# A change to a kernel

A Trainium2 kernel in raw Bass. Each change is traced through the code before it is run; then its result is given, and at the end why.

## The inputs

From the reference program:

~~~python
kernel_name = 'mk_gnn_resnorm_d1_gnn_r8_0c96a6'
_drawn_inputs = setup_inputs
def setup_inputs(seed: int=0):
    np.random.seed(seed)
    _w = jnp.asarray
    def _rec_inputs():
        import jax
        import jax.numpy as jnp
        _gk = jax.random.key(seed)
        x = -0.0006008 + 1.001 * jax.random.normal(jax.random.fold_in(_gk, 1), (6250, 128), jnp.float32)
        src = jax.random.randint(jax.random.fold_in(_gk, 2), (200000,), 0, 6250, jnp.int32)
        dst = jax.random.randint(jax.random.fold_in(_gk, 3), (200000,), 0, 6250, jnp.int32)
        _o = jnp.argsort(dst, stable=True)
        src = src[_o]
        dst = dst[_o]
        edge_type_65 = jax.random.randint(jax.random.fold_in(_gk, 12), (200000,), 0, 65, jnp.int32)
        return (x, src, dst, edge_type_65)
    x, src, dst, edge_type_65 = _rec_inputs()
    def _L0_gnn_setup():
        import jax, jax.numpy as jnp
        import numpy as np
        EPS = 1e-05
        key = jax.random.key(seed)
        ks = jax.random.split(key, 10)
        N, E, F_IN, F_OUT, R = (2500, 80000, 128, 128, 65)
        x = jax.random.normal(ks[0], (N, F_IN), dtype=jnp.float32)
        edge_index = jax.random.randint(ks[1], (2, E), 0, N, dtype=jnp.int64)
        edge_type = jax.random.randint(ks[2], (E,), 0, R, dtype=jnp.int64)
        s = 1.0 / np.sqrt(F_IN)
        W_rel = jax.random.normal(ks[3], (R, F_IN, F_OUT), dtype=jnp.float32) * s
        W_root = jax.random.normal(ks[4], (F_IN, F_OUT), dtype=jnp.float32) * s
        bias = jax.random.normal(ks[5], (F_OUT,), dtype=jnp.float32) * s
        W_res = jax.random.normal(ks[6], (F_IN, F_OUT), dtype=jnp.float32) * s
        b_res = jax.random.normal(ks[7], (F_OUT,), dtype=jnp.float32) * s
        gamma = jnp.ones((F_OUT,), dtype=jnp.float32)
        beta = jnp.zeros((F_OUT,), dtype=jnp.float32)
        return {'x': x, 'edge_index': edge_index, 'edge_type': edge_type, 'W_rel': W_rel, 'W_root': W_root, 'bias': bias, 'W_res': W_res, 'b_res': b_res, 'gamma': gamma, 'beta': beta}
    _L0_gnn_all = _L0_gnn_setup()
    _L0_gnn_in = {k: v for k, v in _L0_gnn_all.items() if k in ('W_rel', 'W_root', 'bias', 'W_res', 'b_res', 'gamma', 'beta')}
    del _L0_gnn_all
    return {'x': x, 'src': src, 'dst': dst, 'edge_type_65': edge_type_65, 'L0_gnn_W_rel': _L0_gnn_in['W_rel'], 'L0_gnn_W_root': _L0_gnn_in['W_root'], 'L0_gnn_bias': _L0_gnn_in['bias'], 'L0_gnn_W_res': _L0_gnn_in['W_res'], 'L0_gnn_b_res': _L0_gnn_in['b_res'], 'L0_gnn_gamma': _L0_gnn_in['gamma'], 'L0_gnn_beta': _L0_gnn_in['beta']}
def setup_inputs(seed=0):
    import zlib
    import numpy as np
    out = dict(_drawn_inputs(seed))
    spreads = {'L0_gnn_gamma': (1.0, 0.2), 'L0_gnn_beta': (0.0, 0.1)}
    factors = {}
    for name, (base, spread) in spreads.items():
        noise = np.random.default_rng([zlib.crc32(name.encode()), seed]).standard_normal(out[name].shape)
        drawn = base * np.exp(spread * noise) if base else spread * noise
        out[name] = jnp.asarray(drawn.astype(out[name].dtype))
    for name, factor in factors.items():
        out[name] = (out[name] * factor).astype(out[name].dtype)
    return out
~~~

## The kernel

This version passes the check below. Parts that the changes do not touch are left out, as marked.

~~~python
from contextlib import ExitStack
import concourse.bass as bass
from concourse import mybir
import numpy as np
F32 = mybir.dt.float32
F32R = mybir.dt.float32r
BF16 = mybir.dt.bfloat16
F16 = mybir.dt.float16
I32 = mybir.dt.int32
ALU = mybir.AluOpType
ACT = mybir.ActivationFunctionType
AX = mybir.AxisListType
ENG = mybir.EngineType
P = 128
GC = 32
TC = 128
SLOTS = 6
WIN = 138
# ... lines 19 to 29 stand in the diff
DVE_READ = 36
DVE_SEG = 40
DVE_CMP = 76
DVE_SUM = 94
DVE_W = 96
WARM = 20
DROWS = 3
PE_ROWS = 108
DVE_COLS = 114
PE_OFFS = 116
# ... lines 40 to 45 left out
def gnn(nc, x, src, dst, et, w_rel, w_root, bias, w_res, b_res, gamma, beta, out):
    N, F = x.shape
    E = src.shape[0]
    R = w_rel.shape[0]
    assert F == P and w_rel.shape[1] == P and w_rel.shape[2] == P
    NCH = ceil_div(E, P)
    ELAST = E - (NCH - 1) * P
    G = ceil_div(NCH, GC)
    NPAIR = G
    NTL = ceil_div(NCH, TC)
    NR = NCH - (NTL - 1) * TC
    GT = TC // GC
    GLAST = ceil_div(NR, GC)
    assert NTL >= 2 and NPAIR >= 3 and 0 < ELAST < P
    W6 = SLOTS * R
    OW = (SLOTS + 1) * R + 1
    GN = WIN + SLOTS
    PREG = GN * R
    XT = N // P
    NREM = N - XT * P
    assert XT % 4 == 0 and 0 < NREM
    XPIECE = XT // 4
    NROOT = XT // 4 + 1
    AGG = 1024 + (XT + 1) * 3 * F
# ... lines 70 to 83 left out
    NB = NT // BG
    assert NB * BG == NT and NB > 3
    BNC = 250
    assert N % BNC == 0
    EARLY = N // BNC - 1
    LAST_G = NPAIR - 1
    xtab = nc.dram_tensor("xtab", (N, 2 * F), F32, kind="Internal").ap()
    hinit = nc.dram_tensor("hinit", (P, N), F32, kind="Internal").ap()
    def last_of_group(c):
        return c % GC == GC - 1 or c == NCH - 1
# ... lines 94 to 100 stand in the diff
        def pb(name, shape, dt):
            return ctx.enter_context(nc.psum_tensor(name, shape, dt))
        def sem(name):
            return ctx.enter_context(nc.semaphore(name))
        wsb = sb("wsb", [P, R * F], F32)
        agg = sb("agg", [P, AGG], F32)
        H = sb("H", [P, N + WIN], F32)
        xg = [sb(f"xg{s}", [P, 2 * F], F32R) for s in range(RING)]
        onehot = [sb(f"onehot{s}", [P, OW], F32R) for s in range(NOH)]
        srcr = sb("srcr", [P, P], I32)
# ... lines 111 to 120 left out
        srcf = sb("srcf", [P, P], F32)
# ... lines 122 to 126 left out
        vT = [sb(f"vT{s}", [P, TC], F32) for s in range(2)]
        segT = [sb(f"segT{s}", [P, TC], F32) for s in range(2)]
        srcT = [sb(f"srcT{s}", [P, TC], I32) for s in range(2)]
        offrow = [sb(f"offrow{s}", [1, TC], I32) for s in range(2)]
        brow = sb("brow", [1, NTL * GT], I32)
        lastg = sb("lastg", [P, NTL * GT], F32)
        NFL = 2 * NTL + NTL * GT
# ... lines 134 to 138 left out
        wsum = sb("wsum", [P, F], F32)
        wroot = sb("wroot", [P, F], F32)
        wres = sb("wres", [P, F], F32)
# ... lines 142 to 152 left out
        NS = 3
        lst = sb("lst", [P, NS, BG, 6], F32)
        lmv = sb("lmv", [P, NS, BG, 2], F32)
        lrs = sb("lrs", [P, NS, 4, BG], F32)
        (B_BIAS, B_RES, GAM, BET, BSUM, BAD, MV, STD, SCL, SHF) = (0, 1, 2, 3, 4, 5, 6, 8, 9, 10)
        (T_B, T_NEXT, T_B65, T_LAST, T_BG, T_OFF, T_LASTG, T_OFF2, T_RISE) = range(9)
        XST = (XT + 1) * 2 * F
        XS0 = 512
        XN0 = XS0 + XST
        XN1 = XN0 + (XT + 1) * F
        assert XS0 + 3 * XPIECE * 2 * F >= PREG and XN0 >= PREG and XN1 + 512 == AGG >= 2 * PREG
        pieces = agg[:, XS0:XN0].rearrange("p (t f) -> p t f", f=2 * F)
        stage = agg[:, XS0:XN0].bitcast(F32R).rearrange("p (t f) -> p t f", f=2 * F)
# ... lines 166 to 172 stand in the diff
        oo = [agg[:, PREG + (NT + s * BG) * P:PREG + (NT + (s + 1) * BG) * P].rearrange("p (t f) -> p t f", f=F)
              for s in range(2)]
        assert (NT + 2 * BG) * P <= PREG
        gdst = agg[:, 0:GK].bitcast(I32)
        get = agg[:, GK:2 * GK].bitcast(I32)
        gkeys = agg[:, 2 * GK:3 * GK]
        gjunk = agg[:, 3 * GK:4 * GK]
        assert 4 * GK <= PREG
        gint = srcr[:, 0:3]
        gcol = tcol
        gkey = tcol[:, 4:5]
        gcnt = prod[:, 0:NGK + 1]
        grel = segr[:, 0:R]
        gdl = srcf[:, 0:NBLK]
# ... lines 187 to 201 left out
        TURN_PAIR = PE_ROWS // GC
        tally = tb[CNT_PAIR % 2]
        turn = tb[TURN_PAIR % 2]
        assert TC % (4 * GC) == 0 and SB % 8 == 0
        assert DVE_CMP > PE_CMP and DVE_CMP % GC > 10 and DVE_SUM // GC == CNT_PAIR
        assert PE_CMP + 2 * NCMP <= DVE_SUM and DVE_OFFS // GC == TURN_PAIR and PE_ROWS % GC > 10
        def pair_of_count(t):
            return (t - 1) * TC // GC + CNT_PAIR
        def pair_of_turn(t):
            return (t - 1) * TC // GC + TURN_PAIR
# ... lines 212 to 217 stand in the diff
        consts = sem("consts")
        hi_rdy = sem("hi_rdy")
        lo_rdy = sem("lo_rdy")
        tab_out = sem("tab_out")
        tab_rest = sem("tab_rest")
# ... lines 223 to 230 stand in the diff
        cmp_used = sem("cmp_used")
        count_rdy = sem("count_rdy")
        raw_free = sem("raw_free")
        turn_ps = sem("turn_ps")
        colsT_rdy = sem("colsT_rdy")
        offc_rdy = sem("offc_rdy")
        off_ps = sem("off_ps")
        offs_rdy = sem("offs_rdy")
        oh_rdy = sem("oh_rdy")
        gath = [sem(f"gath{s}") for s in range(RING)]
        agg_ps = sem("agg_ps")
# ... lines 242 to 305 left out
        def registers(ap, engine, hi):
            return nc.values_load_multi_w_load_instructions(
                ap, engines=[engine], min_val=0, max_val=hi, skip_runtime_bounds_check_because=CLAMPED)[1]
        def both_paths(eng, fast, general):
            eng.wait_ge(flag_rdy, 1)
            bad = eng.value_load(flag[0:1, 0:1], min_val=0, max_val=P)
            with eng.If(bad == 0):
                fast()
            with eng.Else():
                general()
        def each_chunk(eng, one_chunk):
            with eng.Fori(0, NCH - 1) as i:
# ... lines 318 to 325 stand in the diff
        @block.sync
        def _(sp):
            def load_rows(t):
                a, n = t * TC * P, TC * P
# ... lines 330 to 338 stand in the diff
                            sp.dma_start(tile[1:TC, 0:P], rows(vec, HALO, n - HALO)).then_inc(rows_in, 16)
                        else:
                            sp.dma_start(tile[:, 0:P], rows(vec, a - HALO, a - HALO + n)).then_inc(rows_in, 16)
                        sp.dma_start(tile[:, P:HW], rows(vec, a + HALO, a + HALO + n)).then_inc(rows_in, 16)
                    return
                m = NR - 1
                b = a + m * P
                sp.dma_start(srcr[0:m, :], rows(src, a, b)).then_inc(rows_in, 16)
                sp.dma_start(srcr[m:m + 1, 0:ELAST], src[b:E].rearrange("(a e) -> a e", a=1)).then_inc(rows_in, 16)
                for tile, vec in ((dsth, dst), (eth, et)):
# ... lines 349 to 355 stand in the diff
                sp.dma_start(xnat[:, lo:hi, :], x[0:XT * P, :].rearrange("(p t) f -> p t f", t=XT)[:, lo:hi, :]
                             ).then_inc(x_in[q], 16)
            sp.wait_ge(cleared, 4)
            sp.dma_start(xnat[0:NREM, XT, :], x[XT * P:N, :]).then_inc(x_in[4], 16)
            sp.dma_start(wroot[:], w_root).then_inc(wroot_in, 16)
            sp.dma_start(wres[:], w_res).then_inc(wroot_in, 16)
            for c, a in ((B_BIAS, bias), (B_RES, b_res), (GAM, gamma), (BET, beta)):
                sp.dma_start(col(c), colvec(a)).then_inc(small_in, 16)
            for q in range(5):
                sp.wait_ge(lo_rdy, q + 1)
                sp.wait_ge(hi_rdy, q + 1)
                if q < 4:
                    lo, hi = q * XPIECE, (q + 1) * XPIECE
                    sp.dma_start(xtab[0:XT * P, :].rearrange("(p t) f -> p t f", t=XT)[:, lo:hi, :],
                                 pieces[:, lo:hi, :]).then_inc(tab_out if q < 3 else tab_rest, 16)
                else:
                    sp.dma_start(xtab[XT * P:N, :], pieces[0:NREM, XT, :]).then_inc(tab_rest, 16)
            sp.dma_start(wsb[:, 0:WLO * F].rearrange("p (r f) -> p r f", f=F),
# ... lines 374 to 382 stand in the diff
            for t in range(2, NTL):
                sp.wait_ge(raw_free, t)
                load_rows(t)
            def fast():
                pass
            def general():
                sp.wait_ge(hinit_out, 16)
                sp.wait_ge(h_add, NPAIR - 2)
                sp.dma_start(H[:, 0:N], hinit).then_inc(g_hin, 16)
                def one_chunk(i, n):
                    sp.wait_ge(g_turn, i + 1)
                    sp.sem_inc(sp_turn)
                    for k, a in enumerate((src, dst, et)):
                        sp.dma_start(gint[0:n, k:k + 1],
                                     a[bass.ds(i * P, n)].rearrange("(p a) -> p a", a=1)).then_inc(g_in, 16)
                    def block(j, m, lo):
                        sp.wait_ge(g_used, i * (NGK + 1) + j + 1)
                        sp.sem_inc(sp_turn)
                        for tile, vec in ((gdst, dst), (get, et)):
                            sp.dma_start(tile[:, 0:m], vec[lo].rearrange("(a e) -> a e", a=1).to_broadcast([P, m])
                                         ).then_inc(g_blk, 16)
                    with sp.Fori(0, NGK) as j:
                        block(j, GK, bass.ds(j * GK, GK))
# ... lines 406 to 412 left out
            def rows(a, b, n):
                return a[b * BG * P:b * BG * P + n * P, :].rearrange("(t p) f -> p t f", p=P)
            for b in range(NB):
# ... lines 416 to 418 left out
                if b < NB - 1:
                    sp.dma_start(rows(out, b, BG), oo[s]).then_inc(o_out[s], 16)
                else:
                    sp.dma_start(rows(out, b, BG - 1), oo[s][:, 0:BG - 1, :]).then_inc(o_out[s], 16)
# ... lines 423 to 426 left out
        def _(pool):
            nc.gpsimd.memset(dsth[:, 0:P], -1).then_inc(cleared, 1)
            nc.gpsimd.memset(eth[:, 0:P], 0).then_inc(cleared, 1)
            nc.gpsimd.iota(dpad[:], [[1, P]], base=N + 100, channel_multiplier=0).then_inc(cleared, 1)
            nc.gpsimd.memset(xnat[:, XT, :], 0.0).then_inc(cleared, 1)
            nc.gpsimd.memset(ones[:], 1.0).then_inc(consts, 1)
            pool.wait_ge(consts, 1)
            nc.gpsimd.affine_select(out=ident[:], in_=ones[:], compare_op=ALU.is_equal, fill=0.0, base=0,
                                    pattern=[[-1, P]], channel_multiplier=1).then_inc(consts, 1)
            nc.gpsimd.affine_select(out=sel[:].rearrange("p (g k) -> p g k", k=GC),
                                    in_=ones[:].rearrange("p (g k) -> p g k", k=GC), compare_op=ALU.is_equal, fill=0.0,
                                    base=0, pattern=[[-GC, GT], [0, GC]], channel_multiplier=1).then_inc(consts, 1)
            nc.gpsimd.affine_select(out=self_[:], in_=ones[:, 0:GT], compare_op=ALU.is_equal, fill=0.0, base=0,
                                    pattern=[[-GC, GT]], channel_multiplier=1).then_inc(consts, 1)
            for s in range(2):
                nc.gpsimd.affine_select(out=sell[s][:], in_=ones[:, 0:GT], compare_op=ALU.is_equal, fill=0.0,
                                        base=1 - GC, pattern=[[-GC, GT]], channel_multiplier=1).then_inc(consts, 1)
            pool.wait_ge(consts, 6)
            nc.gpsimd.affine_select(out=sell[1][:, GLAST - 1:GLAST], in_=ones[:, 0:1], compare_op=ALU.is_equal,
                                    fill=0.0, base=1 - NR, pattern=[[0, 1]], channel_multiplier=1).then_inc(consts, 1)
            nc.gpsimd.memset(H[:, N:N + WIN], 0.0).then_inc(consts, 1)
            nc.gpsimd.iota(iota3[:], [[IW, 3], [1, IW + 1]], base=0, channel_multiplier=0,
                           allow_small_or_imprecise_dtypes=True).then_inc(consts, 1)
# ... lines 450 to 469 stand in the diff
                def one_chunk(i, n):
                    pool.wait_ge(g_in, 48 * (i + 1))
                    pool.sem_inc(pool_turn)
                    pool.indirect_dma_start(
                        out=gx[:], out_offset=None, in_=x,
                        in_offset=bass.IndirectOffsetOnAxis(ap=gint[:, 0:1], axis=0)).then_inc(g_x, 16)
                each_chunk(pool, one_chunk)
            both_paths(pool, fast, general)
        @block.tensor
        def _(pe):
            def sum_matches(t, j):
# ... lines 481 to 486 left out
                for g in range(h * SB // 8, (h + 1) * SB // 8):
                    for back in range(2):
# ... lines 489 to 491 left out
                        rows = bass.AP(tensor=full.tensor, offset=full.offset + at + 4 * g * step,
                                       ap=[list(full.ap[0]), [step, 4], [1, P]])
                        ins = nc.tensor.matmul(tally[:].rearrange("p (k e) -> p k e", e=P), identb[:], rows,
                                               start=(j == 0 and g == 0 and back == 0),
                                               stop=(j == NCMP - 1 and g == SB // 4 - 1 and back == 1))
                ins.then_inc(cmp_used, 1)
            def turn_rows(t):
# ... lines 499 to 502 left out
                nc.tensor.transpose(turn[:, 0:P], vrow[:], ident[:])
                nc.tensor.transpose(turn[:, P:2 * P], segr[:], ident[:])
                if t >= 1:
                    nc.tensor.transpose(turn[:, 2 * P:3 * P], srcf[:], ident[:])
                nc.tensor.matmul(turn[:, 3 * P:3 * P + 1], sel[:], tc(T_B), start=True, stop=True).then_inc(turn_ps, 1)
            def turn_offsets(t):
                pe.wait_ge(offc_rdy, t + 1)
                nc.tensor.matmul(turn[0:1, 0:P], tc(T_OFF2), ident[:], start=True, stop=True)
                nc.tensor.matmul(turn[0:1, P:P + GT], tc(T_B), self_[:], start=True, stop=True)
                nc.tensor.matmul(turn[:, 2 * P:2 * P + GT], lastm[:], sell[t == NTL - 1][:], start=True,
                                 stop=True).then_inc(off_ps, 1)
            def root_transpose(b):
# ... lines 515 to 527 left out
                for k in range(n):
                    ins = nc.tensor.transpose(root_bank(b)[0][:, k * P:(k + 1) * P], xnat[:, 4 * b + k, :], ident[:])
                ins.then_inc(root_tr, 1)
            def root_product(b):
                n = 4 if b < NROOT - 1 else 1
                if b == 0:
                    pe.wait_ge(wsum_rdy, 1)
                if NXT <= b < UP:
                    pe.wait_ge(up_h, b - NXT + 1)
                if b > UP:
                    pe.wait_ge(root_h, b - UP)
                pe.wait_ge(root_xT, b + 1)
# ... lines 540 to 550 stand in the diff
                elif c < NRB:
                    pe.wait_ge(up_h, UP - NPS + c + 1)
                else:
                    pe.wait_ge(evac, c - NRB + 1)
# ... lines 555 to 574 stand in the diff
            def transform(p, lo, hi):
# ... lines 576 to 582 stand in the diff
                        pe.wait_ge(h_add, p - 1)
                    for t in range(1, NTL):
                        if p == pair_of_turn(t):
                            pe.wait_ge(offs_rdy, t + 1)
                        if p == pair_of_count(t):
# ... lines 588 to 599 stand in the diff
            root_transpose(1)
            sum_matches(0, 2)
            sum_matches(0, 3)
            root_transpose(2)
            root_product(0)
            sum_matches(0, 4)
            sum_matches(0, 5)
            root_product(1)
            root_product(2)
            root_transpose(3)
# ... lines 610 to 618 left out
            for c in range(NCH):
                p, i, t, k = c // GC, c % GC, c // TC, c % TC
                aggregate(c)
                if p >= 1 and i >= 2:
                    n = pair_len(p) - 2
                    lo, hi = R * (i - 2) // n, R * (i - 1) // n
                    if hi > lo:
                        transform(p - 1, lo, hi)
# ... lines 627 to 631 left out
                if t + 1 < NTL:
# ... lines 633 to 641 left out
            def fast():
                transform(NPAIR - 1, 0, R)
            def general():
                def one_chunk(i, n):
# ... lines 646 to 648 left out
                    for q in range(GMM):
                        hi = min(512, R * F - 512 * q)
                        if q >= 1:
                            pe.wait_ge(g_st, i * GMM + q)
                        nc.tensor.matmul(ps[q % 4][:, 0:hi], gxT[:], wsb[:, 512 * q:512 * q + hi], start=True,
# ... lines 654 to 676 left out
        def _(act):
            def evacuate(c, off):
                p = g = c // GC
                n = SLOTS + 1 if last_of_group(c) else SLOTS
                act.wait_ge(agg_ps, c + 1)
# ... lines 682 to 685 left out
                nc.scalar.activation(agg_group(g)[:, :, bass.ds(off, n)],
                                     ps[c % NRB][:, 0:n * R].rearrange("f (n r) -> f r n", r=R), ACT.Copy).then_inc(evac, 1)
            def root_copy(b):
                n = 4 if b < NROOT - 1 else 1
                act.wait_ge(root_tr, b + 1)
                if NXT <= b < UP:
                    act.wait_ge(root_ps, b - NXT + 1)
                if b >= UP:
                    act.wait_ge(root_ps, b - 1)
                nc.scalar.activation(root_x(b)[:, 0:n * P], root_bank(b)[0][:, 0:n * P], ACT.Copy).then_inc(root_xT, 1)
            def root_up(b):
                act.wait_ge(root_ps, b + 1)
                o, i = root_nodes(b)
                nc.scalar.activation(o, i, ACT.Identity, bias=col(BSUM), scale=1.0).then_inc(up_h, 1)
            def split(q):
# ... lines 701 to 709 stand in the diff
            for q in range(5):
                split(q)
# ... lines 712 to 733 stand in the diff
                t, k = c // TC, c % TC
                if k == 0:
                    act.wait_ge(offs_rdy, t + 1)
                if c % 4 == 0:
                    offs = registers(offrow[t % 2][0:1, k:k + 4], ENG.Activation, WIN - 1)
                if c == GC:
                    act.wait_ge(root_tr, NROOT)
# ... lines 741 to 748 stand in the diff
                pass
            def general():
                def one_chunk(i, n):
                    act.wait_ge(g_tr, i + 1)
                    nc.scalar.activation(gxT[:], tb[0][:, 0:P], ACT.Copy).then_inc(g_xT, 1)
                each_chunk(act, one_chunk)
            both_paths(act, fast, general)
            act.wait_ge(norm_rdy, 1)
            nc.scalar.activation(col(STD), col(STD), ACT.Sqrt).then_inc(std_rdy, 1)
            act.wait_ge(norm_rdy, 2)
# ... lines 759 to 764 left out
            def scale_rows(b):
# ... lines 766 to 768 left out
                for t in range(BG - DROWS):
                    n = NLAST if b * BG + t == NT - 1 else P
                    ins = nc.scalar.activation(oo[b % 2][0:n, t, :], rows_ps(b, t)[0:n, :], ACT.Identity,
                                               bias=lrs[0:n, b % NS, 3, t:t + 1], scale=lrs[0:n, b % NS, 2, t:t + 1])
                ins.then_inc(o_rdy, 1)
# ... lines 774 to 783 left out
        def _(dve):
            steps = [0]
            def step(ins):
                ins.then_inc(dstep, 1)
                steps[0] += 1
                return steps[0]
            def split(q):
                lo, hi = (q * XPIECE, (q + 1) * XPIECE) if q < 4 else (XT, XT + 1)
                dve.wait_ge(hi_rdy, q + 1)
# ... lines 793 to 802 stand in the diff
                if t >= 1:
                    dve.wait_ge(turn_ps, t)
                    dve.wait_ge(off_ps, t)
# ... lines 806 to 814 stand in the diff
                prod_at = step(nc.vector.tensor_scalar(prod[:], dsth[:], tc(T_B), float(R), ALU.subtract, ALU.mult))
                rise_at = step(nc.vector.tensor_tensor(tc(T_RISE), tc(T_NEXT), tc(T_B), ALU.subtract))
                return wide_at, prod_at, rise_at
            def segments_of(t, wide_at, prod_at, rise_at):
                last = int(t == NTL - 1)
                dve.wait_ge(dstep, prod_at)
                nc.vector.scalar_tensor_tensor(out=rel[:], in0=prod[:], scalar=1.0, in1=eth[:], op0=ALU.mult, op1=ALU.add)
                if t >= 1:
                    dve.wait_ge(up_h, UP)
                    nc.vector.scalar_tensor_tensor(out=keys[:, 0:EW], in0=prod[:, 0:EW], scalar=1.0, in1=eth[:, 0:EW],
                                                   op0=ALU.mult, op1=ALU.add)
                seg_at = step(nc.vector.scalar_tensor_tensor(out=segr[:], in0=prod[:, HALO:EW], scalar=1.0, in1=eth[:, HALO:EW], op0=ALU.mult, op1=ALU.add))
                nc.vector.tensor_scalar(carry[:], dsth[:, HALO:EW], tc(T_NEXT), notlast[:, last:last + 1],
                                        ALU.is_equal, ALU.mult)
                dve.wait_ge(dstep, wide_at)
                low_at = step(nc.vector.scalar_tensor_tensor(out=low[:], in0=low[:], scalar=1.0, in1=wide[:], op0=ALU.mult, op1=ALU.add))
                dve.wait_ge(dstep, seg_at)
                nc.vector.scalar_tensor_tensor(out=move[:], in0=eth[:, HALO:EW], scalar=float(W6), in1=segr[:],
                                               op0=ALU.add, op1=ALU.subtract).then_inc(raw_free, 1)
# ... lines 834 to 836 left out
                move_at = step(nc.vector.scalar_tensor_tensor(out=move[:], in0=move[:], scalar=1.0, in1=carry[:], op0=ALU.mult, op1=ALU.mult))
                dve.wait_ge(dstep, move_at)
                seg_at = step(nc.vector.scalar_tensor_tensor(out=segr[:], in0=segr[:], scalar=1.0, in1=move[:], op0=ALU.mult, op1=ALU.add))
                return low_at, seg_at
            def shifted(s, n, w):
                full = rel[:]
                return bass.AP(tensor=full.tensor, offset=full.offset + s, ap=[list(full.ap[0]), [1, n], [1, w]])
            def compare(t, j):
                h, n = j % 2, SB // 2
                lo = HALO - (j + 1) * n
                o = same[:, h * n * EW:(h + 1) * n * EW].rearrange("p (k e) -> p k e", e=EW)[:, :, lo:EW]
                here = (keys if t >= 1 else rel)[:, lo:EW].rearrange("p (a e) -> p a e", a=1).to_broadcast([P, n, EW - lo])
                if t * NCMP + j >= 2:
                    dve.wait_ge(cmp_used, t * NCMP + j - 1)
                nc.vector.scalar_tensor_tensor(out=o, in0=here, scalar=1.0, in1=shifted(lo + j * n + 1, n, EW - lo),
                                               op0=ALU.mult, op1=ALU.is_equal).then_inc(cmp_rdy, 1)
# ... lines 853 to 856 left out
            def weights(t, low_at):
# ... lines 858 to 864 left out
                over_at = step(nc.vector.scalar_tensor_tensor(out=low[:], in0=low[:], scalar=1.0, in1=wide[:], op0=ALU.mult, op1=ALU.add))
                dve.wait_ge(dstep, at)
                at = step(nc.vector.tensor_scalar(vrow[:], vrow[:], SCALE, None, ALU.mult))
                dve.wait_ge(dstep, over_at)
                nc.vector.tensor_reduce(flags[:, 2 * t:2 * t + 1], low[:], AX.X, ALU.max).then_inc(rows_rdy, 1)
            def columns_of(t):
                s = t % 2
                dve.wait_ge(turn_ps, t + 1)
                if t >= 2:
                    dve.wait_ge(agg_ps, TC * (t - 1))
                nc.vector.tensor_copy(vT[s][:], turn[:, 0:P])
                ins = nc.vector.tensor_copy(segT[s][:], turn[:, P:2 * P])
                if t >= 1:
                    ins = nc.vector.tensor_copy(srcT[s][:], turn[:, 2 * P:3 * P])
                ins.then_inc(colsT_rdy, 1)
                at = step(nc.vector.tensor_copy(tc(T_BG), turn[:, 3 * P:3 * P + 1]))
                dve.wait_ge(dstep, at)
                nc.vector.tensor_tensor(tc(T_OFF), tc(T_B), tc(T_BG), ALU.subtract)
                at = step(nc.vector.tensor_tensor(tc(T_LASTG), tc(T_LAST), tc(T_BG), ALU.subtract))
                dve.wait_ge(dstep, at)
                nc.vector.tensor_scalar(tc(T_OFF2), tc(T_OFF), 0.0, float(WIN - 1), ALU.max, ALU.min)
                nc.vector.tensor_scalar(lastm[:], ones[:], tc(T_LASTG), None, ALU.mult).then_inc(offc_rdy, 1)
            def offsets_of(t):
                s, lo, hi = t % 2, t * GT, (t + 1) * GT
                dve.wait_ge(off_ps, t + 1)
                if t >= 2:
                    dve.wait_ge(evac, TC * (t - 1))
                nc.vector.tensor_copy(offrow[s][:], turn[0:1, 0:P])
                nc.vector.tensor_copy(brow[0:1, lo:hi], turn[0:1, P:P + GT])
                nc.vector.tensor_copy(lastg[:, lo:hi], turn[:, 2 * P:2 * P + GT])
                if t == LAST_G // GT:
                    at = P + LAST_G % GT
                    nc.vector.tensor_scalar(flags[0:1, NFL:NFL + 1], turn[0:1, at:at + 1], float(EARLY * BNC), None,
                                            ALU.is_lt)
                nc.vector.tensor_scalar(flags[:, 2 * NTL + lo:2 * NTL + hi], turn[:, 2 * P:2 * P + GT], float(WIN - 1),
                                        None, ALU.is_gt).then_inc(offs_rdy, 1)
            def one_hot(c):
                t, k, o = c // TC, c % TC, c % NOH
                if k == 0:
                    dve.wait_ge(colsT_rdy, t + 1)
                if c >= NOH:
                    dve.wait_ge(agg_ps, c - NOH + 2)
                nc.vector.tensor_scalar(onehot[o][:].rearrange("p (a b) -> p a b", a=3), iota3[:, :, 0:IW], segT[t % 2][:, k:k + 1], vT[t % 2][:, k:k + 1],
                                        ALU.is_equal, ALU.mult).then_inc(oh_rdy, 1)
# ... lines 909 to 912 left out
            def add_group(g):
# ... lines 914 to 917 left out
                    dve.wait_ge(hinit_out, 16)
                else:
                    dve.wait_ge(h_add, g)
                base = registers(brow[0:1, g:g + 1], ENG.DVE, N - 1)[0]
                nc.vector.scalar_tensor_tensor(out=tmph[:], in0=iota3[:, 0, 0:WIN], scalar=lastg[:, g:g + 1],
                                               in1=tb[g % 2][:, 0:WIN], op0=ALU.is_le,
                                               op1=ALU.mult).then_inc(h_tmp, 1)
                dve.wait_ge(h_tmp, g + 1)
                h = H[:, bass.ds(base, WIN)]
# ... lines 927 to 932 stand in the diff
            dve.wait_ge(dstep, at)
            at = step(nc.vector.tensor_scalar(notlast[:], notlast[:], -1.0, 1.0, ALU.mult, ALU.add))
# ... lines 935 to 942 stand in the diff
                compare(0, 2 * q + 1)
                split(q)
                if q == 1:
                    dve.wait_ge(small_in, 64)
                    dve.wait_ge(wroot_in, 32)
                    bsum_at = step(nc.vector.tensor_tensor(col(BSUM), col(B_BIAS), col(B_RES), ALU.add))
                    nc.vector.tensor_tensor(wsum[:], wroot[:], wres[:], ALU.add).then_inc(wsum_rdy, 1)
            split(4)
# ... lines 951 to 966 stand in the diff
                    add_group(p - 2)
                if t + 1 < NTL:
                    if k == DVE_READ:
                        wide_at, prod_at, rise_at = rows_of(t + 1)
                    if k == DVE_SEG:
                        low_at, seg_at = segments_of(t + 1, wide_at, prod_at, rise_at)
                    if DVE_CMP <= k < DVE_CMP + 2 * NCMP and k % 2 == 0:
                        compare(t + 1, (k - DVE_CMP) // 2)
                    if k == DVE_SUM:
                        count(t + 1)
# ... lines 977 to 982 left out
                if c == NCH - GC:
                    dve.wait_ge(offs_rdy, NTL)
# ... lines 985 to 989 left out
            def block_stats(lo, hi):
                for c in range(lo, hi):
# ... lines 992 to 1001 left out
            def general():
                NST = 8
                dve.wait_ge(agg_ps, NCH)
                dve.wait_ge(evac, NCH)
                dve.wait_ge(g_hin, 16)
                nc.vector.tensor_scalar(gblk, iota3[:, 0, 0:NBLK], -float(HB), None, ALU.mult).then_inc(g_used, 1)
# ... lines 1008 to 1012 left out
                def one_chunk(i, n):
# ... lines 1014 to 1017 left out
                    nc.vector.scalar_tensor_tensor(out=gkey, in0=gint[:, 1:2], scalar=float(R), in1=gint[:, 2:3],
                                                   op0=ALU.mult, op1=ALU.add).then_inc(g_step, 1)
                    dve.wait_ge(g_step, st + 3)
                    nc.vector.tensor_scalar(gdl, gblk, gcol[:, 1:2], None, ALU.add).then_inc(g_step, 1)
                    for j in range(NGK + 1):
                        m = GK if j < NGK else GREM
                        dve.wait_ge(g_blk, 32 * (i * (NGK + 1) + j + 1))
                        nc.vector.scalar_tensor_tensor(out=gkeys[:, 0:m], in0=gdst[:, 0:m], scalar=float(R),
                                                       in1=get[:, 0:m], op0=ALU.mult, op1=ALU.add).then_inc(g_key, 1)
# ... lines 1027 to 1036 left out
                    nc.vector.tensor_scalar(grel, iota3[:, 0, 0:R], gcol[:, 0:1], gcol[:, 3:4], ALU.is_equal,
                                            ALU.mult).then_inc(g_step, 1)
                    dve.wait_ge(g_step, st + 8)
                    dve.wait_ge(g_step, st + 6)
                    adds = R - GMM
                    r = a = 0
                    for q in range(GMM):
                        dve.wait_ge(g_mm, i * GMM + q + 1)
                        m = min(4, R - 4 * q)
                        for k in range(m):
                            part = ps[q % 4][:, k * F:(k + 1) * F]
                            if r == 0:
                                ins = nc.vector.tensor_scalar(gmsg[:], part, grel[:, 0:1], None, ALU.mult)
                            else:
# ... lines 1051 to 1054 left out
                                ins = nc.vector.scalar_tensor_tensor(out=gmsg[:], in0=part, scalar=grel[:, r:r + 1],
                                                                     in1=gmsg[:], op0=ALU.mult, op1=ALU.add)
                            r += 1
                            if k == m - 1:
                                ins.then_inc(g_st, 1)
                            else:
                                ins.then_inc(g_msg, 1)
# ... lines 1062 to 1090 left out
            def row_scales(b):
# ... lines 1092 to 1096 left out
                nc.vector.scalar_tensor_tensor(out=lrs[:, s, 3, :], in0=lmv[:, s, :, 0], scalar=-1.0,
                                               in1=lrs[:, s, 2, :], op0=ALU.mult, op1=ALU.mult).then_inc(lnorm_rdy, 1)
            def scale_last_rows(b):
# ... lines 1100 to 1102 left out
                for t in range(BG - DROWS, BG):
                    n = NLAST if b * BG + t == NT - 1 else P
                    ins = nc.vector.tensor_scalar(oo[b % 2][0:n, t, :], rows_ps(b, t)[0:n, :], lrs[0:n, b % NS, 2, t:t + 1],
                                                  lrs[0:n, b % NS, 3, t:t + 1], ALU.mult, ALU.add)
                ins.then_inc(d_rdy, 1)
            step = [0]
            def tail():
# ... lines 1110 to 1118 left out
                nc.vector.tensor_tensor(col(SCL), col(SCL), col(GAM), ALU.mult).then_inc(bn_step, 1)
                dve.wait_ge(bn_step, k0 + 3)
                nc.vector.tensor_tensor(col(SHF), col(MV), col(SCL), ALU.mult).then_inc(bn_step, 1)
                dve.wait_ge(bn_step, k0 + 4)
                nc.vector.tensor_tensor(col(SHF), col(BET), col(SHF), ALU.subtract).then_inc(norm_rdy, 1)
# ... lines 1124 to 1138 left out
_INS = ['x', 'src', 'dst', 'edge_type_65', 'L0_gnn_W_rel', 'L0_gnn_W_root', 'L0_gnn_bias', 'L0_gnn_W_res',
# ... lines 1140 to 1155 left out
~~~

## The check

Each version is built for the chip and then run in the instruction-level simulator with its race detector on. The run must end, and the outputs must be finite and agree with the reference within bounds. A version can fail by a data race, a semaphore race, a deadlock, NaN or inf, wrong values, a read of memory that it has not written, or a refusal by the build. The simulator fills memory that was never written with NaN and refuses most reads of bytes that still belong to an earlier tile.

## Change 1, to the kernel above

~~~diff
--- before.py
+++ after.py
@@ -19,11 +19,10 @@
 HALO = 64
 SB = 16
 RING = 18
+FX = 34
 NOH = 10
 NPS = 6
 NRB = 5
-HI_AHEAD = 12
-LO_AHEAD = 4
 UP = 6
 CMAX = 12
 PE_CMP = 70
@@ -94,7 +93,7 @@
     def pair_len(p):
         return min(GC, NCH - p * GC)
     def row_loads(t):
-        return 8 + 5 * t if t < NTL - 1 else 8 + 5 * (NTL - 2) + 7
+        return 7 + 5 * t if t < NTL - 1 else 7 + 5 * (NTL - 2) + 7
     with ExitStack() as ctx:
         def sb(name, shape, dt):
             return ctx.enter_context(nc.sbuf_tensor(name, shape, dt))
@@ -166,7 +165,7 @@
         xnat = agg[:, XN0:XN1].rearrange("p (t f) -> p t f", f=F)
         rest = agg[:, XN1:AGG]
         head = agg[:, 0:XS0]
-        WLO = R - RING
+        WLO = R - FX
         first_x = wsb[:, WLO * F:R * F].rearrange("p (c f) -> p c f", f=F)
         xTs = [xT, rest[:, 0:512], head[:, 0:512]]
         xin = agg[:, PREG:PREG + NT * P].rearrange("p (t f) -> p t f", f=F)
@@ -212,6 +211,7 @@
         rows_in = sem("rows_in")
         x_in = [sem(f"x_in{s}") for s in range(5)]
         w_in = sem("w_in")
+        w_late = sem("w_late")
         wroot_in = sem("wroot_in")
         small_in = sem("small_in")
         cleared = sem("cleared")
@@ -223,8 +223,8 @@
         srcf_rdy = sem("srcf_rdy")
         src_ps = sem("src_ps")
         src_rdy = sem("src_rdy")
-        first_hi = sem("first_hi")
-        first_lo = sem("first_lo")
+        src_in = sem("src_in")
+        first_in = [sem(f"first_in{c}") for c in range(FX)]
         rows_rdy = sem("rows_rdy")
         identb_rdy = sem("identb_rdy")
         cmp_rdy = sem("cmp_rdy")
@@ -318,8 +318,15 @@
                 one_chunk(i, P)
             one_chunk(NCH - 1, ELAST)
         GMM = ceil_div(R, 4)
-        def rows_in_sbuf(c):
-            return xg[c % RING]
+        def row_parts(c):
+            return 1 if c < FX else 2
+        def rows_in_sbuf(c, part):
+            if c < FX:
+                return first_x[:, c, :]
+            return xg[(c - FX) % RING][:, part * F:(part + 1) * F]
+        def marks(c, lo, hi):
+            m = onehot[c % NOH][:, lo:hi]
+            return m.bitcast(F32) if c < FX else m
         def agg_group(g):
             base = (g % 2) * PREG
             return agg[:, base:base + PREG].rearrange("f (r n) -> f r n", r=R)
@@ -330,9 +337,12 @@
                 def rows(vec, lo, hi):
                     return vec[lo:hi].rearrange("(c e) -> c e", e=P)
                 if t == 0:
+                    sp.dma_start(srcr[:], rows(src, a, a + n)).then_inc(src_in, 16)
+                    sp.wait_ge(cleared, 3)
                     sp.dma_start(dend[:], dst[E - 1:E].rearrange("(a e) -> a e", a=1).to_broadcast([P, 1])).then_inc(rows_in, 16)
                 if t < NTL - 1:
-                    sp.dma_start(srcr[:], rows(src, a, a + n)).then_inc(rows_in, 16)
+                    if t >= 1:
+                        sp.dma_start(srcr[:], rows(src, a, a + n)).then_inc(rows_in, 16)
                     for tile, vec in ((dsth, dst), (eth, et)):
                         if t == 0:
                             sp.dma_start(tile[0:1, HALO:P], vec[0:HALO].rearrange("(a e) -> a e", a=1)).then_inc(rows_in, 16)
@@ -349,7 +359,6 @@
                     sp.dma_start(tile[0:NR, 0:P], rows(vec, a - HALO, E)).then_inc(rows_in, 16)
                     sp.dma_start(tile[0:m, P:HW], rows(vec, a + HALO, E)).then_inc(rows_in, 16)
                 sp.dma_start(dsth[m:m + 1, P:HW], dpad[0:1, :]).then_inc(rows_in, 16)
-            sp.wait_ge(cleared, 3)
             load_rows(0)
             for q in range(4):
                 lo, hi = q * XPIECE, (q + 1) * XPIECE
@@ -374,9 +383,9 @@
                          w_rel[0:WLO].rearrange("r p f -> p r f")).then_inc(w_in, 16)
             sp.wait_ge(raw_free, 1)
             load_rows(1)
-            sp.wait_ge(first_lo, RING)
+            sp.wait_ge(agg_ps, FX + 1)
             sp.dma_start(wsb[:, WLO * F:R * F].rearrange("p (r f) -> p r f", f=F),
-                         w_rel[WLO:R].rearrange("r p f -> p r f")).then_inc(w_in, 16)
+                         w_rel[WLO:R].rearrange("r p f -> p r f")).then_inc(w_late, 16)
             sp.wait_ge(up_h, UP)
             sp.wait_ge(root_h, NROOT - UP)
             sp.dma_start(hinit, H[:, 0:N]).then_inc(hinit_out, 16)
@@ -450,20 +459,21 @@
             nc.gpsimd.memset(rest, 0.0).then_inc(consts, 1)
             nc.gpsimd.memset(head, 0.0).then_inc(consts, 1)
             pool.wait_ge(src_rdy, 1)
-            for c in range(RING):
+            for c in range(FX):
                 pool.indirect_dma_start(
                     out=first_x[:, c, :], out_offset=None, in_=x,
-                    in_offset=bass.IndirectOffsetOnAxis(ap=srcT[0][:, c:c + 1], axis=0)).then_inc(gath[c], 16)
+                    in_offset=bass.IndirectOffsetOnAxis(ap=srcT[0][:, c:c + 1], axis=0)).then_inc(first_in[c], 16)
             pool.wait_ge(tab_out, 16 * 3)
             pool.wait_ge(tab_rest, 16 * 2)
-            for c in range(RING, NCH):
-                t, k = c // TC, c % TC
+            for c in range(FX, NCH):
+                t, k, i = c // TC, c % TC, c - FX
                 if k == 0:
                     pool.wait_ge(colsT_rdy, t + 1)
-                pool.wait_ge(agg_ps, c - RING + 2)
+                if i >= RING:
+                    pool.wait_ge(agg_ps, c - RING + 2)
                 pool.indirect_dma_start(
-                    out=xg[c % RING][:], out_offset=None, in_=xtab.bitcast(F32R),
-                    in_offset=bass.IndirectOffsetOnAxis(ap=srcT[t % 2][:, k:k + 1], axis=0)).then_inc(gath[c % RING], 16)
+                    out=xg[i % RING][:], out_offset=None, in_=xtab.bitcast(F32R),
+                    in_offset=bass.IndirectOffsetOnAxis(ap=srcT[t % 2][:, k:k + 1], axis=0)).then_inc(gath[i % RING], 16)
             def fast():
                 pass
             def general():
@@ -540,11 +550,10 @@
                 nc.tensor.matmul(root_bank(b)[1][:, 0:n * P], wsum[:], root_x(b)[:, 0:n * P], start=True,
                                  stop=True).then_inc(root_ps, 1)
             def aggregate(c):
-                o = c % NOH
-                if c < RING:
-                    pe.wait_ge(first_lo, c + 1)
+                if c < FX:
+                    pe.wait_ge(first_in[c], 16)
                 else:
-                    pe.wait_ge(gath[c % RING], 16 * (c // RING + 1))
+                    pe.wait_ge(gath[(c - FX) % RING], 16 * ((c - FX) // RING + 1))
                 pe.wait_ge(oh_rdy, c + 1)
                 if c < NXT:
                     pe.wait_ge(root_xT, UP - NXT + c + 1)
@@ -555,20 +564,19 @@
                 w = OW if last_of_group(c) else W6
                 carried = c % GC > 0
                 bank = ps[c % NRB]
+                n_own, n_carry = row_parts(c), row_parts(c - 1) if carried else 0
                 def own_sum(part):
-                    rows = rows_in_sbuf(c)[:, part * F:(part + 1) * F]
-                    return nc.tensor.matmul(bank[:, 0:w], rows, onehot[o][:, 0:w], start=(part == 0), stop=(part == 1 and not carried))
+                    return nc.tensor.matmul(bank[:, 0:w], rows_in_sbuf(c, part), marks(c, 0, w), start=(part == 0),
+                                            stop=(part == n_own - 1 and part >= n_carry))
                 def carry_sum(part):
-                    rows = rows_in_sbuf(c - 1)[:, part * F:(part + 1) * F]
-                    return nc.tensor.matmul(bank[:, 0:R + 1], rows, onehot[(c - 1) % NOH][:, W6:W6 + R + 1],
-                                            start=False, stop=(part == 1))
-                own_sum(0)
-                if carried:
-                    carry_sum(0)
-                    own_sum(1)
-                    carry_sum(1).then_inc(agg_ps, 1)
-                else:
-                    own_sum(1).then_inc(agg_ps, 1)
+                    return nc.tensor.matmul(bank[:, 0:R + 1], rows_in_sbuf(c - 1, part), marks(c - 1, W6, W6 + R + 1),
+                                            start=False, stop=(part == n_carry - 1 and part >= n_own - 1))
+                for part in range(2):
+                    if part < n_own:
+                        ins = own_sum(part)
+                    if part < n_carry:
+                        ins = carry_sum(part)
+                ins.then_inc(agg_ps, 1)
             def pair_rhs(p, r):
                 a = (p % 2) * PREG
                 return agg[:, a:a + PREG].rearrange("f (r n) -> f r n", r=R)[:, r, 0:WIN]
@@ -576,7 +584,7 @@
                 if lo == 0:
                     pe.wait_ge(evac, min((p + 1) * GC, NCH))
                     if p == 0:
-                        pe.wait_ge(w_in, 32)
+                        pe.wait_ge(w_in, 16)
                     if p == 1:
                         pe.wait_ge(root_h, NROOT - UP)
                     if p >= 2:
@@ -588,12 +596,15 @@
                             pe.wait_ge(count_rdy, t + 1)
                 o = tb[p % 2][:, 0:WIN]
                 for r in range(lo, hi):
+                    if p == 0 and r == WLO:
+                        pe.wait_ge(w_late, 16)
                     ins = nc.tensor.matmul(o, wsb[:, r * F:(r + 1) * F], pair_rhs(p, r), start=(r == 0), stop=(r == R - 1))
                 if hi == R:
                     ins.then_inc(trans_ps, 1)
-            pe.wait_ge(consts, 7)
+            pe.wait_ge(consts, 2)
             pe.wait_ge(srcf_rdy, 1)
             nc.tensor.transpose(turn[:, 2 * P:3 * P], srcf[:], ident[:]).then_inc(src_ps, 1)
+            pe.wait_ge(consts, 7)
             sum_matches(0, 0)
             sum_matches(0, 1)
             root_transpose(0)
@@ -701,9 +712,6 @@
                 lo, hi = (q * XPIECE, (q + 1) * XPIECE) if q < 4 else (XT, XT + 1)
                 act.wait_ge(x_in[q], 16)
                 nc.scalar.activation(stage[:, lo:hi, 0:F], xnat[:, lo:hi, :], ACT.Copy).then_inc(hi_rdy, 1)
-            def first_rows(c):
-                act.wait_ge(gath[c], 16)
-                nc.scalar.activation(xg[c][:, 0:F], first_x[:, c, :], ACT.Copy).then_inc(first_hi, 1)
             act.wait_ge(consts, 1)
             nc.scalar.activation(cols[:, 15:16], ones[:, 0:1], ACT.Copy)
             act.wait_ge(cleared, 3)
@@ -712,22 +720,16 @@
             act.wait_ge(consts, 11)
             root_copy(0)
             root_copy(1)
-            first_rows(0)
-            first_rows(1)
             root_copy(2)
             root_up(0)
             root_up(1)
             root_up(2)
             root_copy(3)
-            first_rows(2)
-            first_rows(3)
             root_copy(4)
             root_copy(5)
             root_up(3)
             root_up(4)
             root_up(5)
-            for c in range(4, HI_AHEAD):
-                first_rows(c)
             act.wait_ge(tab_out, 16 * 3)
             offs = ()
             for c in range(NCH):
@@ -741,8 +743,6 @@
                     act.wait_ge(root_ps, NROOT)
                     act.wait_ge(tab_rest, 16 * 2)
                 evacuate(c, offs[c % 4])
-                if c + HI_AHEAD < RING:
-                    first_rows(c + HI_AHEAD)
                 if c % 4 == 0 and UP + c // 4 < NROOT:
                     root_copy(UP + c // 4)
             def fast():
@@ -793,10 +793,6 @@
                 nc.vector.scalar_tensor_tensor(out=stage[:, lo:hi, F:2 * F], in0=xnat[:, lo:hi, :], scalar=1.0,
                                                in1=stage[:, lo:hi, 0:F], op0=ALU.mult,
                                                op1=ALU.subtract).then_inc(lo_rdy, 1)
-            def first_rest(c):
-                dve.wait_ge(first_hi, c + 1)
-                nc.vector.scalar_tensor_tensor(out=xg[c][:, F:2 * F], in0=first_x[:, c, :], scalar=1.0,
-                                               in1=xg[c][:, 0:F], op0=ALU.mult, op1=ALU.subtract).then_inc(first_lo, 1)
             def rows_of(t):
                 d = dsth[:, HALO:EW]
                 dve.wait_ge(rows_in, 16 * row_loads(t))
@@ -806,9 +802,8 @@
                 nc.vector.tensor_tensor(tc(T_NEXT), dsth[:, EW:EW + 1], dend[:], ALU.min)
                 nc.vector.tensor_tensor(tc(T_LAST), dsth[:, EW - 1:EW], dend[:], ALU.min)
                 b_at = step(nc.vector.tensor_copy(tc(T_B), dsth[:, HALO:HALO + 1]))
-                ins = nc.vector.tensor_copy(srcf[:], srcr[:])
-                if t == 0:
-                    ins.then_inc(srcf_rdy, 1)
+                if t >= 1:
+                    nc.vector.tensor_copy(srcf[:], srcr[:])
                 nc.vector.scalar_tensor_tensor(out=low[:], in0=dsth[:, HALO + 1:EW + 1], scalar=1.0, in1=d, op0=ALU.mult, op1=ALU.is_lt)
                 wide_at = step(nc.vector.scalar_tensor_tensor(out=wide[:], in0=dsth[:, 0:P], scalar=1.0, in1=d, op0=ALU.mult, op1=ALU.is_ge))
                 dve.wait_ge(dstep, b_at)
@@ -927,6 +922,10 @@
                 nc.vector.scalar_tensor_tensor(out=h, in0=tmph[:], scalar=1.0 / SCALE, in1=h, op0=ALU.mult,
                                                op1=ALU.add).then_inc(h_add, 1)
             nc.vector.memset(flags[:, NFL:NFL + 1], 0.0)
+            dve.wait_ge(src_in, 16)
+            nc.vector.tensor_copy(srcf[:], srcr[:]).then_inc(srcf_rdy, 1)
+            dve.wait_ge(src_ps, 1)
+            nc.vector.tensor_copy(srcT[0][:], turn[:, 2 * P:3 * P]).then_inc(src_rdy, 1)
             dve.wait_ge(consts, 7)
             nc.vector.tensor_reduce(notlast[:, 0:1], sell[0][:], AX.X, ALU.add)
             at = step(nc.vector.tensor_reduce(notlast[:, 1:2], sell[1][:], AX.X, ALU.add))
@@ -935,8 +934,6 @@
             dve.wait_ge(dstep, at)
             low_at, seg_at = segments_of(0, *rows_of(0))
             nc.vector.tensor_copy(identb[:], ident[:]).then_inc(identb_rdy, 1)
-            dve.wait_ge(src_ps, 1)
-            nc.vector.tensor_copy(srcT[0][:], turn[:, 2 * P:3 * P]).then_inc(src_rdy, 1)
             dve.wait_ge(dstep, seg_at)
             for q in range(HALO // SB):
                 compare(0, 2 * q)
@@ -951,16 +948,12 @@
             count(0)
             weights(0, low_at)
             columns_of(0)
-            for c in range(LO_AHEAD):
-                first_rest(c)
             offsets_of(0)
             dve.wait_ge(consts, 9)
             dve.wait_ge(dstep, bsum_at)
             for c in range(NCH):
                 p, i, t, k = c // GC, c % GC, c // TC, c % TC
                 one_hot(c)
-                if c + LO_AHEAD < RING:
-                    first_rest(c + LO_AHEAD)
                 if 6 <= c < 6 + 4 * (NROOT - UP) and c % 4 == 2:
                     root_add(UP + (c - 6) // 4)
                 if p >= 2 and i == 6:
~~~

### Trace

1. Hunks in diff order.
 - Constants: `FX = 34` added, `HI_AHEAD` and `LO_AHEAD` removed.
 - `row_loads`: base 8 becomes 7.
 - `WLO = R - FX`, so `first_x` covers 34 blocks of `wsb`.
 - Semaphores: `w_late`, `src_in` and `first_in[34]` added; `first_hi` and `first_lo` removed.
 - Helpers: `row_parts`, `rows_in_sbuf(c, part)`, `marks`.
 - `load_rows(0)`: the `srcr` load goes first on `src_in`; the `cleared` wait moves inside.
 - SP: late weights wait on `agg_ps` and count on `w_late`.
 - Pool: 34 direct gathers, then ring gathers indexed by `i = c - FX`.
 - PE: `aggregate` waits, flags and parts; `transform` waits; `consts` 2 then 7.
 - ACT: `first_rows` removed. DVE: `first_rest` removed, `srcf`/`srcT[0]` copies moved early.

2. Numbers: E=200000 gives NCH=1563 and ELAST=64; NTL=13, NR=27; R=65, W6=390, OW=456; XT=48, NROOT=13. WLO=31, so `first_x` is blocks 31 to 64 of `wsb`, exactly 34x128 columns. No tensor grows. The semaphores change by a net 34; the unprinted names leave the total open, but the printed lists are short of the 256 on the core, of which some are reserved.

3. Does `rows_in` still add up? For t=0: `dend` is one, each of `dsth` and `eth` gets three, so 7. `srcr` now counts on `src_in`. For t=1: `srcr` plus two per tile is 5, total 12 = 7+5. For t=12: two `srcr` loads, two printed loads per tile and the `dpad` load are 7, total 7+55+7. The formula matches all three.

4. Does the moved `cleared` wait leave a load racing a memset? `sp.wait_ge(cleared, 3)` now follows only the `srcr` load. The three increments come from memsets of `dsth` and `eth` and the iota into `dpad`; none writes `srcr`. All `dsth`/`eth` loads follow the wait. Closed.

5. Early source chain. DVE waits `src_in` 16, copies `srcr` to `srcf`, increments `srcf_rdy`. PE waits `consts` 2 and `srcf_rdy` 1, transposes into `turn[:, 2P:3P]`, increments `src_ps`. DVE waits `src_ps`, writes `srcT[0]`, increments `src_rdy`; Pool waits that. Could the chain cycle? Pool's constants need neither PE nor DVE, and SP's first DMA needs nothing, so it runs.

 Is `ident` really done at `consts` 2? Increment 1 is `ones`, 2 is `ident`, 3 is `sel`. The Trainium skill's GPSIMD page says an instruction completes when all eight cores are done, and each core takes instructions in FIFO order, so `sel` cannot count before `ident`. The value 2 names one increment. `pe.wait_ge(consts, 7)` still stands before the sums.

6. Buffer reuse around `srcf` and `srcr`. `load_rows(1)` overwrites `srcr` after `raw_free` 1, which DVE issues after it has waited on `src_ps`; the copy had finished by then. `rows_of(1)` overwrites `srcf` only at k=36, after that same `src_ps` wait, so the transpose's read is over. `if t >= 1` keeps the later copies, and `turn_rows` reads `srcf` only then. Lines 499 to 502, with its wait, are left out, but `rows_rdy` still follows the copy on DVE.

7. PSUM bank `turn`: can PE write there while DVE reads `srcT[0]`'s source? After the transpose PE goes on to `sum_matches(0, 0)`, which writes `tally`, the other `tb` tensor; its opening waits are left out. `turn_rows` needs `vrow` from `weights`, much later on DVE. The printed order shows no overlap.

8. `first_x` fill and use. Pool gathers c=0..33 each into its own block, `first_in[c]` reaching 16 once. PE waits `first_in[c]` 16 before `aggregate(c)`. The carry of c=33 reads block 32, waited one trip earlier. The low weight DMA fills blocks 0 to 30, disjoint. Does anything else live in blocks 31 to 46, gathered earlier now? The printed lines use `wsb` only for weights and `first_x`; nothing shows another alias.

9. Late weights overwrite `first_x`. The last reader is c=34, whose carry reads `rows_in_sbuf(33, 0)` since 34%32=2. SP waits `agg_ps` FX+1 = 35, which counts chunks 0 to 34. The matmul increment fires on completion and matmuls complete in order, so every reader has finished. Gather writes precede through `first_in`.

10. `transform(0)` starts at c=34, after `aggregate(34)`: lo=0, hi=2. It waits `w_in` 16, its sole increment now. r=31 lies in the trip i=16 (65*14//30=30, 65*15//30=32), c=48, where `w_late` 16 is waited. SP's path there: `raw_free` 1, `load_rows(1)`, `agg_ps` 35; PE has passed 34 already, so no cycle. Later pairs come after in PE order, as does the general path.

 SP's blocking delays `hinit`: its waits `up_h` 6 and `root_h` 7 come from ACT and from DVE at c=6..30; `add_group(0)` needs it at pair 2. `rows_of(1)` uses `load_rows(1)`, issued before the block. No cycle.

11. Ring. c=34: slot 0, PE waits `gath[0]` 16. c=51: slot 17. c=52: slot 0, Pool waits `agg_ps` 36, which covers c=34's own read and its carry in c=35; PE waits 32. c=1562: i=1528, slot 16, value 16*85; Pool waits 1546. Each later increment is issued after PE passed the earlier wait. The first ring use needs no wait since `first_rows` is gone, and `xtab` is protected by `tab_out` 48 and `tab_rest` 32. Those stores do not depend on gathers. `srcT` for t=0 is covered by `src_rdy`; at t=1 `colsT_rdy` 2.

12. Accumulation flags.
 - c=0: one own, start and stop true.
 - c=1: own stop false (0>=1 fails), carry stop true.
 - c=34: n_own 2, n_carry 1. own0 start; carry0 stop false (0>=1 fails); own1 stop true.
 - c=35: own0, carry0, own1 without stop (1>=2 fails), carry1 stop.
 - c=64: no carry, own1 stop.
 Own always starts first and covers w columns, including the 66 of the carry.

13. Operand types. `first_x` is F32 and `marks` gives the F32R one-hot bitcast to F32 for c<34, so both operands match in every matmul; at c=34 the carry is all F32 and the own all F32R, both landing in fp32 PSUM. 456 columns fit the 512 limit. A single full-precision x product replaces hi plus lo, so values hold.

14. Removed waits. ACT's `gath` and `first_hi` served only `xg`. `first_lo` for PE implied DVE progress that `oh_rdy` c+1 also implies. ACT still waits `tab_out` before evacuating into `agg`. `onehot` reuse is still held by `agg_ps` c-NOH+2.

15. Weighing: no printed line leads to a fault. The riskiest new access is the late weight DMA over `first_x`, closed by `sp.wait_ge(agg_ps, FX + 1)` together with `pe.wait_ge(w_late, 16)` at r=31. The residual doubt is the unprinted lines. The forecast is that the version should pass.

Verdict before the run: it passes the check (chance of passing: 88 in 100).

### Result

The version passed the check. It also gave the right result on a Trainium2 chip.

## Why change 1 passed

A near version failed with a semaphore race:

~~~text
SemaphoreRace: SP (I-96) increments semaphore 106:w_in from 16 to 32 and is not ordered after PE (I-6885)'s wait for it >= 16, which can be met by SP (I-88) (incremented it to 16) and also by this update: on hardware the wait may pass after either.
~~~

From that version to this one:

~~~diff
--- before.py
+++ after.py
@@ -212,4 +212,5 @@
         x_in = [sem(f"x_in{s}") for s in range(5)]
         w_in = sem("w_in")
+        w_late = sem("w_late")
         wroot_in = sem("wroot_in")
         small_in = sem("small_in")
@@ -385,5 +386,5 @@
             sp.wait_ge(agg_ps, FX + 1)
             sp.dma_start(wsb[:, WLO * F:R * F].rearrange("p (r f) -> p r f", f=F),
-                         w_rel[WLO:R].rearrange("r p f -> p r f")).then_inc(w_in, 16)
+                         w_rel[WLO:R].rearrange("r p f -> p r f")).then_inc(w_late, 16)
             sp.wait_ge(up_h, UP)
             sp.wait_ge(root_h, NROOT - UP)
@@ -597,5 +598,5 @@
                 for r in range(lo, hi):
                     if p == 0 and r == WLO:
-                        pe.wait_ge(w_in, 32)
+                        pe.wait_ge(w_late, 16)
                     ins = nc.tensor.matmul(o, wsb[:, r * F:(r + 1) * F], pair_rhs(p, r), start=(r == 0), stop=(r == R - 1))
                 if hi == R:
~~~

The easiest place to break is the split weight load. The low blocks of `wsb` arrive early. The upper 34 blocks first hold `first_x`, so SP reloads them only after `sp.wait_ge(agg_ps, FX + 1)`, when chunk 34, the last reader, has finished. PE now waits for the two parts separately: `pe.wait_ge(w_in, 16)` when `transform(0, ...)` begins, and `pe.wait_ge(w_late, 16)` at `r == WLO`, which is 31.

The near version put both DMAs on `w_in` and waited for 16, then 32. Its message says the update from 16 to 32 is "not ordered after" PE's wait for 16, which either DMA can then help meet. The code shows why: PE issues chunk 34's aggregate before the wait for 16, so `agg_ps` can reach 35 and release SP's second DMA while that wait is still pending, and no printed wait orders that DMA after the first one's increment.

The message supplies the deciding rule. The DMA skill page gives the ground for it on hardware: up to 16 engines raise one semaphore independently, so with two DMAs in flight a count of 16 need not mean that the first has landed. With `w_late`, each semaphore has a single increment of 16. The old kernel shared `w_in` safely because PE waited only for the total, 32. The near version on a chip: not run.

The trace in hindsight. Step 10 decided it: "waits `w_in` 16, its sole increment now", with the second wait at c=48. Step 9 shows that the reload follows the last reader. Step 10 did not spell out what sharing one semaphore would have broken; the near version's message supplies that.

Recounted and right: the load counts 7, 12 and 69; `agg_ps` 35; the lo and hi values 30 and 32; slot 16 and the value 16*85 for chunk 1562.

Steps 6 and 7 leaned on left-out opening waits of `turn_rows` and `sum_matches`. The pass, with the race detector on, settles those doubts for the simulator; the chip run shows a right result but proves no ordering.

To carry over. When a wait for the total of two DMAs on one semaphore is split into an early and a late wait, check whether the second DMA can be issued before the early wait has passed and before the first DMA's increment is complete; if it can, give each DMA its own semaphore or order the second DMA after that wait or after the first DMA's full increment.
